# A change to a kernel

A Trainium2 kernel in raw Bass. Each change is traced through the code before it is run; then its result is given, and at the end why.

## The inputs

From the reference program:

~~~python
kernel_name = 'mk_metaformer_d1_conv_nhwc512_r4_fe1062'
_drawn_inputs = setup_inputs
def setup_inputs(seed: int=0):
    np.random.seed(seed)
    _w = jnp.asarray
    def _rec_inputs():
        import jax
        import jax.numpy as jnp
        _gk = jax.random.key(seed)
        x = -0.000125 + 0.9999 * jax.random.normal(jax.random.fold_in(_gk, 1), (16, 16, 16, 128), jnp.float32)
        return x
    x = _rec_inputs()
    def _L0_conv_setup():
        import jax, jax.numpy as jnp
        import numpy as np
        B, H, W, C = (16, 16, 16, 128)
        DIM, VDIM = (64, 64)
        key = jax.random.key(seed)
        ks = jax.random.split(key, 5)
        s = 0.02
        return {'x': jax.random.normal(ks[0], (B, H, W, C), jnp.float32), 'Wq': jax.random.normal(ks[1], (C, DIM), jnp.float32) * s, 'bq': jnp.zeros((DIM,), jnp.float32), 'Wk': jax.random.normal(ks[2], (C, VDIM), jnp.float32) * s, 'bk': jnp.zeros((VDIM,), jnp.float32), 'Wv': jax.random.normal(ks[3], (C, VDIM), jnp.float32) * s, 'bv': jnp.zeros((VDIM,), jnp.float32), 'Wr': jax.random.normal(ks[4], (DIM, C), jnp.float32) * s, 'br': jnp.zeros((C,), jnp.float32)}
    _L0_conv_all = _L0_conv_setup()
    _L0_conv_in = {k: v for k, v in _L0_conv_all.items() if k in ('Wq', 'bq', 'Wk', 'bk', 'Wv', 'bv', 'Wr', 'br')}
    del _L0_conv_all
    def _L0_ffn_setup():
        import jax, jax.numpy as jnp
        import numpy as np
        NUM_EXPERTS = 8
        TOP_K = 2
        key = jax.random.key(seed)
        ks = jax.random.split(key, 6)
        B, S, D, F, E = (2, 512, 128, 384, NUM_EXPERTS)
        scale = 0.02
        return {'x': jax.random.normal(ks[0], (B, S, D), dtype=jnp.float32), 'Wg': jax.random.normal(ks[1], (D, E), dtype=jnp.float32) * scale, 'W1': jax.random.normal(ks[2], (E, D, F), dtype=jnp.float32) * scale, 'W2': jax.random.normal(ks[3], (E, F, D), dtype=jnp.float32) * scale, 'W3': jax.random.normal(ks[4], (E, D, F), dtype=jnp.float32) * scale, 'b3': jax.random.normal(ks[5], (E, F), dtype=jnp.float32) * scale}
    _L0_ffn_all = _L0_ffn_setup()
    _L0_ffn_in = {k: v for k, v in _L0_ffn_all.items() if k in ('Wg', 'W1', 'W2', 'W3', 'b3')}
    del _L0_ffn_all
    return {'x': x, 'L0_conv_Wq': _L0_conv_in['Wq'], 'L0_conv_bq': _L0_conv_in['bq'], 'L0_conv_Wk': _L0_conv_in['Wk'], 'L0_conv_bk': _L0_conv_in['bk'], 'L0_conv_Wv': _L0_conv_in['Wv'], 'L0_conv_bv': _L0_conv_in['bv'], 'L0_conv_Wr': _L0_conv_in['Wr'], 'L0_conv_br': _L0_conv_in['br'], 'L0_ffn_Wg': _L0_ffn_in['Wg'], 'L0_ffn_W1': _L0_ffn_in['W1'], 'L0_ffn_W2': _L0_ffn_in['W2'], 'L0_ffn_W3': _L0_ffn_in['W3'], 'L0_ffn_b3': _L0_ffn_in['b3']}
def setup_inputs(seed=0):
    import zlib
    import numpy as np
    out = dict(_drawn_inputs(seed))
    spreads = {'L0_conv_bq': (0.0, 0.8),
     'L0_conv_bk': (0.0, 0.8),
     'L0_conv_bv': (0.0, 0.8),
     'L0_conv_br': (0.0, 0.1)}
    factors = {'L0_conv_Wq': 8.0,
     'L0_conv_Wk': 8.0,
     'L0_conv_Wv': 8.0,
     'L0_conv_Wr': 8.0,
     'L0_ffn_Wg': 8.0,
     'L0_ffn_W1': 7.884,
     'L0_ffn_W2': 7.832,
     'L0_ffn_W3': 7.863,
     'L0_ffn_b3': 8.0}
    for name, (base, spread) in spreads.items():
        noise = np.random.default_rng([zlib.crc32(name.encode()), seed]).standard_normal(out[name].shape)
        drawn = base * np.exp(spread * noise) if base else spread * noise
        out[name] = jnp.asarray(drawn.astype(out[name].dtype))
    for name, factor in factors.items():
        out[name] = (out[name] * factor).astype(out[name].dtype)
    return out
~~~

## The kernel

This version passes the check below. Parts that the changes do not touch are left out, as marked.

~~~python
from contextlib import ExitStack
import concourse.bass as bass
from concourse import mybir
F32 = mybir.dt.float32
F32R = mybir.dt.float32r
BF16 = mybir.dt.bfloat16
I32 = mybir.dt.int32
U32 = mybir.dt.uint32
ALU = mybir.AluOpType
ACT = mybir.ActivationFunctionType
AX = mybir.AxisListType
P = 128
LN_C_EPS = 1e-6
LN_T_EPS = 1e-5
def ds(start, size):
    return slice(start, start + size) if isinstance(start, int) else bass.ds(start, size)
class Step:
    def __init__(self, pair, offset):
        self.pair, self.offset = pair, offset
        self.par = offset % 2
        self.half = pair + offset // 2
        self.n = pair * 2 + offset
    def shift(self, k):
        return Step(self.pair, self.offset + k)
class Slot:
    def __init__(self, rnd, offset, ring, tiles):
        self.rnd, self.offset, self.size, self.tiles = rnd, offset, ring, tiles
        self.n = rnd * ring + offset
        self.par = offset % 2
        self.ring = offset % ring
        self.round = rnd + offset // ring
    def shift(self, k):
        return Slot(self.rnd, self.offset + k, self.size, self.tiles)
    def has(self, k):
        return not isinstance(self.n, int) or 0 <= self.n + k < self.tiles
def build(nc, x, Wq, bq, Wk, bk, Wv, bv, Wr, br, Wg, W1, W2, W3, b3, out):
    B, H, W, C = x.shape
    TOK = B * H * W
    NT = TOK // P
    DIM = Wq.shape[1]
    VDIM = Wk.shape[1]
    E, _, F = W1.shape
    TPU = 4
    NU = NT // TPU
    IMG = H * W
    K = 2
    KF = F // P
    REGION = TOK + P
    NS = (K * TOK + E * (P - 1)) // P
    SPARE = NS - K * TOK // P
    ROW = P + 2
    RING = 10
    DEST, WEIGHT = P, P + 1
# ... lines 54 to 56 left out
    sorted_rows = nc.dram_tensor("sorted_rows", [E * REGION + SPARE * P, ROW], F32)
    result_rows = nc.dram_tensor("result_rows", [K * TOK + (E + SPARE) * P, P], F32)
    with ExitStack() as ctx:
        def sb(name, shape, dt=F32):
            return ctx.enter_context(nc.sbuf_tensor(name, shape, dt))
        def sem(name):
            return ctx.enter_context(nc.semaphore(name))
        bank = [ctx.enter_context(nc.psum_tensor(f"bank{i}", [P, 512], F32)) for i in range(8)]
        ident = sb("ident", [P, P])
        earlier = sb("earlier", [P, P], BF16)
# ... lines 67 to 79 left out
        bq_col = sb("bq_col", [DIM, 1])
        wr = sb("wr", [DIM, C])
        br_all = sb("br_all", [P, C])
        wq_t = sb("wq_t", [DIM, C])
        wqr = sb("wqr", [P, C])
        bq_wide = sb("bq_wide", [DIM, P])
        bqr = sb("bqr", [P, C])
        wg = sb("wg", [P, E])
        w_all = sb("w_all", [P, E, 3, F])
        w_hi = sb("w_hi", [P, E, 3, F], F32R)
        w_lo = sb("w_lo", [P, E, 3, F], F32R)
        b3_all = sb("b3_all", [P, E, F])
        x_all = sb("x_all", [P, NT, C])
        x1_all = x_all
        stats = sb("stats", [P, 2, TPU, 6])
        mean_var = sb("mean_var", [P, 2, TPU, 2])
        var_eps = sb("var_eps", [P, 2, TPU])
        power = sb("power", [P, 2, TPU])
        rstd = sb("rstd", [P, 2, TPU])
        shift = sb("shift", [P, 2, TPU])
        xn = [sb(f"xn{i}", [P, TPU, C]) for i in range(2)]
        xn_t = sb("xn_t", [P, TPU * P])
# ... lines 102 to 137 left out
        slot_expert = sb("slot_expert", [1, NS], I32)
        xs = [sb(f"xs{i}", [P, ROW]) for i in range(RING)]
        xs_hi = [sb(f"xs_hi{i}", [P, P], F32R) for i in range(2)]
        xs_lo = [sb(f"xs_lo{i}", [P, P], F32R) for i in range(2)]
        silu_h = [sb(f"silu_h{i}", [P, F]) for i in range(2)]
        gate = [sb(f"gate{i}", [P, F]) for i in range(2)]
        act_rows = [sb(f"act_rows{i}", [P, F]) for i in range(2)]
        act_hi = [sb(f"act_hi{i}", [P, F], F32R) for i in range(2)]
        act_lo = [sb(f"act_lo{i}", [P, F], F32R) for i in range(2)]
        w_flat = w_all[:].rearrange("p e j f -> p (e j f)")
        UC = TPU * C
        ys = [w_flat[:, 8 * UC + i * P:8 * UC + (i + 1) * P] for i in range(RING)]
        y0 = [w_flat[:, (0 + i) * UC:(1 + i) * UC] for i in range(2)]
        y1 = [w_flat[:, (2 + i) * UC:(3 + i) * UC] for i in range(2)]
        half_sum = [w_flat[:, (4 + i) * UC:(5 + i) * UC] for i in range(2)]
        res = [w_flat[:, (6 + i) * UC:(7 + i) * UC] for i in range(2)]
        pool_consts = sem("pool_consts")
        dve_consts = sem("dve_consts")
        small_in = sem("small_in")
        expert_in = sem("expert_in")
        w_hi_ready = sem("w_hi_ready")
        w_lo_ready = sem("w_lo_ready")
        wq_t_ps = sem("wq_t_ps")
# ... lines 161 to 204 left out
        waited_dve = sem("waited_dve")
        waited_pool = sem("waited_pool")
        waited_pe = sem("waited_pe")
        counts_ps = sem("counts_ps")
# ... lines 209 to 211 left out
        xs_in = [sem(f"xs_in{i}") for i in range(RING)]
        xst_ps = sem("xst_ps")
        xs_hi_ready = sem("xs_hi_ready")
        xs_lo_ready = sem("xs_lo_ready")
        h_ps = sem("h_ps")
        g_ps = sem("g_ps")
        silu_ready = sem("silu_ready")
        gate_ready = sem("gate_ready")
        act_ready = sem("act_ready")
        actt_ps = sem("actt_ps")
        act_hi_ready = sem("act_hi_ready")
        act_lo_ready = sem("act_lo_ready")
        y_ps = sem("y_ps")
        y_sb = sem("y_sb")
        y_out = [sem(f"y_out{i}") for i in range(RING)]
        y_in = [sem(f"y_in{i}") for i in range(2)]
        half_ready = sem("half_ready")
        res_ready = sem("res_ready")
        out_done = [sem(f"out_done{i}") for i in range(2)]
        POOL_CONSTS = 7
        EXPERT_LOADS = 16 * (3 + KF)
        SCATTERS = K * TPU
        block = ctx.enter_context(nc.Block())
        def at_least(eng, semaphore, value):
            if not (isinstance(value, int) and value <= 0):
                eng.wait_ge(semaphore, value)
        def wait_in_front(eng, own, *waits):
            for semaphore, value in waits:
                eng.wait_ge(semaphore, value)
            eng.sem_inc(own, 1)
        class units:
            @staticmethod
            def has(u):
                return not isinstance(u.n, int) or 0 <= u.n < NU
            @staticmethod
            def upto(n):
                return min(n, NU) if isinstance(n, int) else n
            @staticmethod
            def read(n):
                return [] if isinstance(n, int) and n <= 0 else [(rstd_ready, n), (shift_ready, n)]
        def run_units(eng, iteration):
            for i in range(-1, 2):
                iteration(Step(0, i))
            with eng.Fori(1, NU // 2 - 1) as q:
                iteration(Step(q, 0))
                iteration(Step(q, 1))
            for i in range(NU - 2, NU + 1):
                iteration(Step(0, i))
        def run_slots(eng, step, before=None):
            if before is not None:
                before(Slot(0, 0, RING, NS))
            rounds = (NS - 1) // RING
            for o in range(RING):
                step(Slot(0, o, RING, NS))
            with eng.Fori(1, rounds) as q:
                for o in range(RING):
                    step(Slot(q, o, RING, NS))
            for n in range(rounds * RING, NS + 2):
                step(Slot(0, n, RING, NS))
        @block.sync
        def _(sp):
            def load_x(u):
                at_least(sp, x_in[u.par], u.half * 16)
                sp.dma_start(x_all[:, ds(u.n * TPU, TPU), :].rearrange("p (b s) c -> p b (s c)", s=2),
                             x_tok[:, ds(u.n * 2, 2), :]).then_inc(x_in[u.par], 16)
            load_x(Step(0, 0))
            load_x(Step(0, 1))
            with sp.Fori(1, NU // 2) as q:
                load_x(Step(q, 0))
                load_x(Step(q, 1))
            sp.dma_start(w_all[:, :, 0, :], W1.rearrange("e c f -> c e f")).then_inc(expert_in, 16)
            sp.dma_start(w_all[:, :, 1, :], W3.rearrange("e c f -> c e f")).then_inc(expert_in, 16)
            for k in range(KF):
                sp.dma_start(w_all[:, :, 2, k * C:(k + 1) * C],
# ... lines 286 to 292 left out
            def free_rows(u):
                sp.wait_ge(scattered[u.par], u.half * (16 * SCATTERS) + 16 * SCATTERS)
                sp.sem_inc(rows_free, 1)
            sp.sem_inc(rows_free, 2)
# ... lines 297 to 300 left out
            for e in range(E):
                n_rows = sp.value_load(count_i[0:1, e:e + 1], min_val=0, max_val=TOK)
                sp.dma_start(sorted_rows[ds(n_rows + e * REGION, P), :], pad_rows[:, e, :]).then_inc(pads_in, 16)
            sp.wait_ge(pads_in, 16 * (E + SPARE))
            for i in range(2):
                sp.wait_ge(scattered[i], 16 * SCATTERS * (NU // 2))
            sp.wait_ge(table_ready, 1)
            def load_rows(q, b):
                s = q * RING + b
                at_least(sp, y_out[b], q * 16)
                first = sp.value_load(slot_row[0:1, ds(s, 1)], min_val=0, max_val=E * REGION + (SPARE - 1) * P)
                sp.dma_start(xs[b][:], sorted_rows[ds(first, P), :]).then_inc(xs_in[b], 16)
            for b in range(RING):
                load_rows(0, b)
# ... lines 315 to 319 left out
            for b in range(RING):
                sp.wait_ge(y_out[b], 16 * ((NS - b + RING - 1) // RING))
            def load_results(u):
                at_least(sp, res_ready, u.n - 1)
                for k, y in ((0, y0), (1, y1)):
                    src = result_rows[ds(u.n * TPU * P + k * TOK, TPU * P), :]
                    sp.dma_start(y[u.par][:].rearrange("p (b m) -> p b m", b=2),
                                 src.rearrange("(b p s) c -> p b (s c)", p=P, s=2)).then_inc(y_in[u.par], 16)
# ... lines 328 to 333 left out
        def _(pe):
            def weights_product():
                nc.tensor.transpose(bank[4][0:DIM, 0:P], wq[:], ident[:]).then_inc(wq_t_ps, 1)
                pe.wait_ge(wq_t_sb, 1)
                nc.tensor.matmul(bank[5][:, 0:C], wq_t[:], wr[:], start=True, stop=True).then_inc(wqr_ps, 1)
                pe.wait_ge(bq_wide_ready, 1)
                nc.tensor.matmul(bank[6][:, 0:C], bq_wide[:], wr[:], start=True, stop=True).then_inc(wqr_ps, 1)
            def transpose_xn(u):
                pe.wait_ge(xn_ready, u.n + 1)
                at_least(pe, xnt_sb, u.n)
                for t in range(TPU):
                    last = nc.tensor.transpose(bank[0][:, t * P:(t + 1) * P], xn[u.par][:, t, :], ident[:])
                last.then_inc(xnt_ps, 1)
            def project_kv(u):
                pe.wait_ge(xnt_sb, u.n + 1)
                at_least(pe, exp_done, u.n)
                nc.tensor.matmul(bank[1][:], wkv[:], xn_t[:], start=True, stop=True).then_inc(kv_ps, 1)
            def transpose_probs(u):
                wait_in_front(pe, waited_pe, (probs_ready, u.n + 1), *([(pk_sb, u.n)] if units.has(u.shift(-1)) else []))
                for t in range(TPU):
                    last = nc.tensor.transpose(bank[2][:, t * VDIM:(t + 1) * VDIM],
                                               probs[u.par][0:VDIM, t // 2, (t % 2) * P:(t % 2 + 1) * P],
                                               ident[0:VDIM, 0:VDIM])
                last.then_inc(pk_ps, 1)
            def weigh_tokens(u):
                pe.wait_ge(pk_sb, u.n + 1)
                at_least(pe, mix_sb, u.n)
                for m in range(2):
                    for s in range(2):
                        last = nc.tensor.matmul(bank[3][:, m * VDIM:(m + 1) * VDIM], xn[u.par][:, 2 * m + s, :],
                                                pk[:, 2 * m + s, :], start=(s == 0), stop=(s == 1))
                last.then_inc(xk_ps, 1)
            def mix_channels(u):
                pe.wait_ge(xk_sb, u.n + 1)
                at_least(pe, wqr_sb, 2)
                for m in range(2):
                    last = nc.tensor.matmul(bank[3][VDIM:P, P + m * C:P + (m + 1) * C],
                                            xk[:, m * VDIM:(m + 1) * VDIM], wqr[:], start=True, stop=True)
                last.then_inc(mix_ps, 1)
            def attend(u):
                pe.wait_ge(mix_sb, u.n + 1)
                at_least(pe, x1_ready, u.n)
                for t in range(TPU):
                    m, s = t // 2, t % 2
                    o = bank[4][:, t * C:(t + 1) * C]
                    last = nc.tensor.matmul(o, probs[u.par][VDIM:P, m, s * P:(s + 1) * P],
                                            mix[VDIM:P, m * C:(m + 1) * C], start=True, stop=True)
                last.then_inc(attn_ps, 1)
            def transpose_tn(u):
                pe.wait_ge(tn_ready, u.n + 1)
                at_least(pe, tnt_sb, u.n)
                for t in range(TPU):
                    last = nc.tensor.transpose(bank[5][:, t * P:(t + 1) * P], row_buf[u.par][:, t, 0, 0:C], ident[:])
                last.then_inc(tnt_ps, 1)
            def route(u):
                pe.wait_ge(tnt_sb, u.n + 1)
                at_least(pe, rows_ready, u.n)
                for t in range(TPU):
                    last = nc.tensor.matmul(bank[6][:, t * E:(t + 1) * E], tn_t[:, t * P:(t + 1) * P], wg[:],
                                            start=True, stop=True)
                last.then_inc(logits_ps, 1)
# ... lines 395 to 407 left out
            def iteration(i):
# ... lines 409 to 420 left out
                if units.has(old):
                    route(old)
                    rank(old)
            pe.wait_ge(small_in, 16 * 9)
            pe.wait_ge(pool_consts, POOL_CONSTS)
            weights_product()
            run_units(pe, iteration)
            pe.wait_ge(rows_ready, NU)
            nc.tensor.matmul(bank[7][:, 0:E], all_ones[:], seen[:], start=True, stop=True).then_inc(counts_ps, 1)
            pe.wait_ge(table_ready, 1)
            pe.wait_ge(w_lo_ready, E)
            def transpose_rows(s, b):
                pe.wait_ge(xs_in[b], 16 * s.round + 16)
                at_least(pe, xs_lo_ready, s.n)
                nc.tensor.transpose(bank[0][:, 0:P], xs[b][:, 0:P], ident[:]).then_inc(xst_ps, 1)
            def expert(w, e, j):
                return w[:, ds(e, 1), j, :].rearrange("p a f -> p (a f)")
            def up(s):
                e = pe.value_load(slot_expert[0:1, ds(s.n, 1)], min_val=0, max_val=E - 1)
                hi, lo = xs_hi[s.par][:], xs_lo[s.par][:]
                pe.wait_ge(xs_hi_ready, s.n + 1)
                at_least(pe, silu_ready, s.n - 1)
                at_least(pe, gate_ready, s.n - 1)
                for j in range(2):
                    o = bank[1 + 2 * j + s.par][:, 0:F]
                    nc.tensor.matmul(o, hi, expert(w_hi, e, j), start=True, stop=False)
                    nc.tensor.matmul(o, hi, expert(w_lo, e, j), start=False, stop=False)
                pe.wait_ge(xs_lo_ready, s.n + 1)
                for j in range(2):
                    o = bank[1 + 2 * j + s.par][:, 0:F]
                    nc.tensor.matmul(o, lo, expert(w_hi, e, j), start=False, stop=True).then_inc((h_ps, g_ps)[j], 1)
            def transpose_act(s):
                pe.wait_ge(act_ready, s.n + 1)
                at_least(pe, act_lo_ready, s.n - 1)
                for k in range(KF):
                    last = nc.tensor.transpose(bank[5 + s.par][:, k * P:(k + 1) * P],
                                               act_rows[s.par][:, k * P:(k + 1) * P], ident[:])
                last.then_inc(actt_ps, 1)
            def down(s):
                e = pe.value_load(slot_expert[0:1, ds(s.n, 1)], min_val=0, max_val=E - 1)
                pe.wait_ge(act_hi_ready, s.n + 1)
                at_least(pe, y_sb, s.n)
                terms = [(act_hi, w_hi), (act_hi, w_lo), (act_lo, w_hi)]
                for i, (a, w) in enumerate(terms):
                    if a is act_lo:
                        pe.wait_ge(act_lo_ready, s.n + 1)
                    for k in range(KF):
                        last = nc.tensor.matmul(bank[7][:, 0:C], a[s.par][:, k * P:(k + 1) * P],
                                                w[:, ds(e, 1), 2, k * C:(k + 1) * C].rearrange("p a c -> p (a c)"),
                                                start=(i == 0 and k == 0), stop=(i == 2 and k == KF - 1))
                last.then_inc(y_ps, 1)
            def step(s):
                if s.has(1):
                    transpose_rows(s.shift(1), s.shift(1).ring)
                if s.has(0):
                    up(s)
                if s.has(-1):
                    transpose_act(s.shift(-1))
                if s.has(-2):
                    down(s.shift(-2))
            run_slots(pe, step, lambda s: transpose_rows(s, 0))
        @block.scalar
        def _(act):
            for dst, src in ((wkv[:, 0:VDIM], Wk), (wkv[:, VDIM:P], Wv), (wq[:], Wq), (wr[:], Wr), (wg[:], Wg),
                             (bkv[0:VDIM, :], bk.unsqueeze(1)), (bkv[VDIM:P, :], bv.unsqueeze(1)),
                             (bq_col[:], bq.unsqueeze(1)), (br_all[:], br.partition_broadcast(P))):
                act.dma_start(dst, src).then_inc(small_in, 16)
            def copy_products():
                act.wait_ge(wq_t_ps, 1)
                nc.scalar.activation(wq_t[:], bank[4][0:DIM, 0:P], ACT.Copy).then_inc(wq_t_sb, 1)
                act.wait_ge(wqr_ps, 2)
                nc.scalar.activation(wqr[:], bank[5][:, 0:C], ACT.Copy).then_inc(wqr_sb, 1)
                nc.scalar.activation(bqr[:], bank[6][:, 0:C], ACT.Copy).then_inc(wqr_sb, 1)
            def normalise_x(u):
                act.wait_ge(shift_ready, u.n + 1)
                at_least(act, xk_ps, u.n - 1)
                for t in range(TPU):
                    last = nc.scalar.activation(xn[u.par][:, t, :],
                                                x_all[:, ds(u.n * TPU + t, 1), :].rearrange("p a c -> p (a c)"),
                                                ACT.Identity, bias=shift[:, 0, t:t + 1], scale=rstd[:, 0, t:t + 1])
                last.then_inc(xn_ready, 1)
            def copy_xnt(u):
                act.wait_ge(xnt_ps, u.n + 1)
                at_least(act, kv_ps, u.n)
                nc.scalar.activation(xn_t[:], bank[0][:], ACT.Copy).then_inc(xnt_sb, 1)
            def exp_kv(u):
                act.wait_ge(kv_bias, u.n + 1)
                at_least(act, probs_ready, u.n)
                for m in range(2):
                    last = nc.scalar.activation(exps[:, m, :], bank[1][:, m * IMG:(m + 1) * IMG], ACT.Exp,
                                                bias=exp_bias[:, m:m + 1], accum_out=exp_sum[:, m:m + 1])
                last.then_inc(exp_done, 1)
            def copy_pk(u):
                act.wait_ge(pk_ps, u.n + 1)
                at_least(act, xk_ps, u.n)
                nc.scalar.activation(pk[:], bank[2][:, 0:TPU * VDIM].rearrange("p (t v) -> p t v", t=TPU),
                                     ACT.Copy).then_inc(pk_sb, 1)
            def copy_xk(u):
                act.wait_ge(xk_ps, u.n + 1)
                at_least(act, mix_ps, u.n)
                nc.scalar.activation(xk[:], bank[3][:, 0:P], ACT.Copy).then_inc(xk_sb, 1)
            def normalise_t(u):
                act.wait_ge(shift_ready, u.n + 3)
                act.wait_ge(rows_free, u.n + 1)
                for t in range(TPU):
                    last = nc.scalar.activation(
                        row_buf[u.par][:, t, :, 0:C],
                        x1_all[:, ds(u.n * TPU + t, 1), :].broadcast_to([P, K, C]),
                        ACT.Identity, bias=shift[:, 1, t:t + 1], scale=rstd[:, 1, t:t + 1])
                last.then_inc(tn_ready, 1)
            def copy_tnt(u):
                act.wait_ge(tnt_ps, u.n + 1)
                at_least(act, logits_ps, u.n)
                nc.scalar.activation(tn_t[:], bank[5][:], ACT.Copy).then_inc(tnt_sb, 1)
            def round_weights(u):
                act.wait_ge(expert_in, EXPERT_LOADS)
                nc.scalar.activation(w_hi[:, ds(u.n, 1), :, :].rearrange("p a j f -> p (a j f)"),
                                     w_all[:, ds(u.n, 1), :, :].rearrange("p a j f -> p (a j f)"),
                                     ACT.Copy).then_inc(w_hi_ready, 1)
            def exp_gap(u):
                act.wait_ge(gap_ready, u.n + 1)
                nc.scalar.activation(gap_exp[:], gap[:], ACT.Exp).then_inc(gap_exp_ready, 1)
            def iteration(i):
                new, old = i.shift(1), i.shift(-1)
                if units.has(i):
                    copy_pk(i)
                    copy_xk(i)
# ... lines 548 to 555 left out
                if units.has(new):
                    exp_kv(new)
                if units.has(old):
                    exp_gap(old)
                    round_weights(old)
            copy_products()
            run_units(act, iteration)
            def copy_rows_t(s):
                act.wait_ge(xst_ps, s.n + 1)
                at_least(act, g_ps, s.n - 1)
                at_least(act, xs_lo_ready, s.n - 1)
                nc.scalar.activation(xs_hi[s.par][:], bank[0][:, 0:P], ACT.Copy).then_inc(xs_hi_ready, 1)
            def silu(s):
                act.wait_ge(h_ps, s.n + 1)
                at_least(act, act_ready, s.n - 1)
                nc.scalar.activation(silu_h[s.par][:], bank[1 + s.par][:, 0:F], ACT.Silu).then_inc(silu_ready, 1)
            def copy_act_t(s):
                act.wait_ge(actt_ps, s.n + 1)
                at_least(act, y_ps, s.n - 1)
                nc.scalar.activation(act_hi[s.par][:], bank[5 + s.par][:, 0:F], ACT.Copy).then_inc(act_hi_ready, 1)
            def scale_result(s):
                act.wait_ge(y_ps, s.n + 1)
                at_least(act, y_out[s.ring], s.round * 16)
                nc.scalar.activation(ys[s.ring][:], bank[7][:, 0:C], ACT.Copy,
                                     scale=xs[s.ring][:, WEIGHT:WEIGHT + 1]).then_inc(y_sb, 1)
            def step(s):
                if s.has(1):
                    copy_rows_t(s.shift(1))
                if s.has(-2):
                    copy_act_t(s.shift(-2))
                if s.has(0):
                    silu(s)
                if s.has(-2):
                    scale_result(s.shift(-2))
            run_slots(act, step, copy_rows_t)
            def store(u):
                act.wait_ge(res_ready, u.n + 1)
                act.dma_start(out_tok[:, ds(u.n * 2, 2), :],
                              res[u.par][:].rearrange("p (b m) -> p b m", b=2)).then_inc(out_done[u.par], 16)
# ... lines 595 to 600 left out
        def _(dve):
# ... lines 602 to 611 left out
            def after(ins, semaphore, value):
                ins.then_inc(semaphore, 1)
                dve.wait_ge(semaphore, value)
            def stats_of_x(u):
                wait_in_front(dve, waited_dve, (x_in[u.par], u.half * 16 + 16))
                for t in range(TPU):
                    last = nc.vector.bn_stats(stats[:, 0, t, :],
                                              x_all[:, ds(u.n * TPU + t, 1), :].rearrange("p a c -> p (a c)"))
                last.then_inc(bn_c_steps, 1)
                wait_in_front(dve, waited_dve, (bn_c_steps, u.n * 2 + 1), *units.read(u.n))
                for t in range(TPU):
                    last = nc.vector.bn_aggr(mean_var[:, 0, t, :], stats[:, 0, t, :])
                last.then_inc(bn_c_steps, 1)
# ... lines 625 to 634 left out
            def find_shift(m):
                dve.wait_ge(rstd_ready, m.n + 1)
                at_least(dve, xn_ready, units.upto(m.n))
                at_least(dve, tn_ready, m.n - 2)
                nc.vector.scalar_tensor_tensor(out=shift[:], in0=mean_var[:, :, :, 0], scalar=-1.0, in1=rstd[:],
                                               op0=ALU.mult, op1=ALU.mult).then_inc(shift_ready, 1)
            def add_br(u):
                dve.wait_ge(xn_ready, u.n + 1)
                nc.vector.tensor_tensor(x1_all[:, ds(u.n * TPU, TPU), :], x_all[:, ds(u.n * TPU, TPU), :],
                                        br_all[:].unsqueeze(1).broadcast_to([P, TPU, C]),
                                        ALU.add).then_inc(x_br_ready, 1)
            def add_mix_bias(u):
                dve.wait_ge(mix_ps, u.n + 1)
                at_least(dve, attn_ps, u.n)
                nc.vector.tensor_tensor(mix[VDIM:P, :].rearrange("p (m c) -> p m c", m=2),
                                        bank[3][VDIM:P, P:P + 2 * C].rearrange("p (m c) -> p m c", m=2),
                                        bqr[VDIM:P, :].unsqueeze(1).broadcast_to([VDIM, 2, C]),
                                        ALU.add).then_inc(mix_sb, 1)
            def max_kv(u):
                dve.wait_ge(kv_ps, u.n + 1)
                after(nc.vector.tensor_reduce(col_max[:], bank[1][:].rearrange("p (m n) -> p m n", m=2), AX.X,
                                              ALU.max), max_steps, u.n * 2 + 1)
                after(nc.vector.tensor_scalar(neg_max[:], col_max[:], bkv[:, 0:1], -1.0, ALU.add, ALU.mult),
                      max_steps, u.n * 2 + 2)
                nc.vector.tensor_scalar(exp_bias[:], neg_max[:], bkv[:, 0:1], None, ALU.add).then_inc(kv_bias, 1)
            def normalise_probs(u):
                dve.wait_ge(exp_done, u.n + 1)
                after(nc.vector.reciprocal(inv_sum[:], exp_sum[:]), sum_steps, u.n + 1)
                at_least(dve, attn_ps, u.n - 1)
                for m in range(2):
                    last = nc.vector.tensor_scalar(probs[u.par][:, m, :], exps[:, m, :], inv_sum[:, m:m + 1], None, ALU.mult)
                last.then_inc(probs_ready, 1)
            def add_x(u):
                dve.wait_ge(attn_ps, u.n + 1)
                dve.wait_ge(x_br_ready, u.n + 1)
                nc.vector.tensor_tensor(x1_all[:, ds(u.n * TPU, TPU), :],
                                        bank[4][:].rearrange("p (t c) -> p t c", t=TPU),
                                        x1_all[:, ds(u.n * TPU, TPU), :], ALU.add).then_inc(x1_ready, 1)
            def choose(u):
                wait_in_front(dve, waited_dve, (logits_ps, u.n + 1))
                for t in range(TPU):
                    last = nc.vector.max(top[:, t, :], bank[6][:, t * E:(t + 1) * E])
                after(last, pick_steps, u.n * 3 + 1)
                nc.vector.tensor_tensor(gap[:], top[:, :, 1], top[:, :, 0], ALU.subtract).then_inc(gap_ready, 1)
                for t in range(TPU):
                    last = nc.vector.max_index(top_idx[:, t, :], top[:, t, :], bank[6][:, t * E:(t + 1) * E])
                after(last, pick_steps, u.n * 3 + 2)
                after(nc.vector.tensor_tensor(
                    chosen[:], iota_e[:].unsqueeze(1).unsqueeze(1).broadcast_to([P, K, TPU, E]),
                    top_idx[:, :, 0:K].rearrange("p t k -> p k t").unsqueeze(3).broadcast_to([P, K, TPU, E]),
                    ALU.is_equal), pick_steps, u.n * 3 + 3)
                nc.vector.tensor_tensor(member[:], chosen[:, 0], chosen[:, 1], ALU.add).then_inc(member_ready, 1)
            def split_weights(u):
                dve.wait_ge(w_hi_ready, u.n + 1)
                nc.vector.tensor_tensor(w_lo[:, ds(u.n, 1), :, :].rearrange("p a j f -> p (a j f)"),
                                        w_all[:, ds(u.n, 1), :, :].rearrange("p a j f -> p (a j f)"),
                                        w_hi[:].bitcast(F32)[:, ds(u.n, 1), :, :].rearrange("p a j f -> p (a j f)"),
                                        ALU.subtract).then_inc(w_lo_ready, 1)
            def weigh_and_place(u):
                rows_i = row_buf[u.par][:].bitcast(I32)
                dve.wait_ge(rows_free, u.n + 1)
                nc.vector.tensor_copy(rows_i[:, :, :, DEST], dest_ids[:, ds(u.n * TPU, TPU), :])
                dve.wait_ge(gap_exp_ready, u.n + 1)
                after(nc.vector.tensor_scalar(gap_den[:], gap_exp[:], 1.0, None, ALU.add), weight_steps, u.n * 2 + 1)
                after(nc.vector.reciprocal(row_buf[u.par][:, :, 0, WEIGHT], gap_den[:]), weight_steps, u.n * 2 + 2)
                nc.vector.tensor_tensor(row_buf[u.par][:, :, 1, WEIGHT], gap_exp[:], row_buf[u.par][:, :, 0, WEIGHT],
                                        ALU.mult)
                dve.wait_ge(rank_ps, u.n + 1)
                after(nc.vector.tensor_tensor(place[:], bank[7][:, 0:TPU * E].rearrange("p (t e) -> p t e", e=E),
                                              region[:].unsqueeze(1).broadcast_to([P, TPU, E]), ALU.add),
                      place_steps, u.n * 3 + 1)
                after(nc.vector.tensor_tensor(place_of[:].rearrange("p (k t) e -> p k t e", k=K), chosen[:],
                                              place[:].unsqueeze(1).broadcast_to([P, K, TPU, E]), ALU.mult),
                      place_steps, u.n * 3 + 2)
                with nc.allow_low_precision("whole numbers below 2^24, and sums of up to four ones"):
                    nc.vector.tensor_reduce(position[u.par][:], place_of[:], AX.X, ALU.add)
                    after(nc.vector.tensor_reduce(member_sum[:], member[:].rearrange("p t e -> p e t"), AX.X, ALU.add),
                          place_steps, u.n * 3 + 3)
                nc.vector.tensor_tensor(seen[:], seen[:], member_sum[:], ALU.add).then_inc(rows_ready, 1)
            def iteration(i):
                new, old = i.shift(1), i.shift(-1)
# ... lines 716 to 739 left out
            def link(ins):
                chain[0] += 1
                after(ins, table_steps, chain[0])
# ... lines 743 to 762 left out
            nc.vector.scalar_tensor_tensor(out=slot_row[:], in0=slot_in[:], scalar=float(P), in1=slot_base[:],
                                           op0=ALU.mult, op1=ALU.add).then_inc(table_ready, 1)
            dve.wait_ge(table_ready, 1)
            dve.wait_ge(expert_in, EXPERT_LOADS)
            def gated(s):
                e = dve.value_load(slot_expert[0:1, ds(s.n, 1)], min_val=0, max_val=E - 1)
                dve.wait_ge(g_ps, s.n + 1)
                nc.vector.tensor_tensor(gate[s.par][:], bank[3 + s.par][:, 0:F],
                                        b3_all[:, ds(e, 1), :].rearrange("p a f -> p (a f)"),
                                        ALU.add).then_inc(gate_ready, 1)
                dve.wait_ge(gate_ready, s.n + 1)
                dve.wait_ge(silu_ready, s.n + 1)
                at_least(dve, actt_ps, s.n - 1)
                nc.vector.tensor_tensor(act_rows[s.par][:], silu_h[s.par][:], gate[s.par][:],
                                        ALU.mult).then_inc(act_ready, 1)
            def split_rows(s):
                dve.wait_ge(xs_hi_ready, s.n + 1)
                at_least(dve, g_ps, s.n - 1)
                nc.vector.tensor_tensor(xs_lo[s.par][:], bank[0][:, 0:P], xs_hi[s.par][:].bitcast(F32),
                                        ALU.subtract).then_inc(xs_lo_ready, 1)
            def split_act(s):
                dve.wait_ge(act_hi_ready, s.n + 1)
                at_least(dve, y_ps, s.n - 1)
                nc.vector.tensor_tensor(act_lo[s.par][:], bank[5 + s.par][:, 0:F], act_hi[s.par][:].bitcast(F32),
                                        ALU.subtract).then_inc(act_lo_ready, 1)
            def step(s):
                if s.has(1):
                    split_rows(s.shift(1))
                if s.has(-2):
                    split_act(s.shift(-2))
                if s.has(0):
                    gated(s)
            run_slots(dve, step, split_rows)
            def combine(u):
                dve.wait_ge(y_in[u.par], u.half * 32 + 32)
                nc.vector.tensor_tensor(half_sum[u.par][:], y0[u.par][:], y1[u.par][:], ALU.add).then_inc(half_ready, 1)
                dve.wait_ge(half_ready, u.n + 1)
                at_least(dve, out_done[u.par], u.half * 16)
                nc.vector.tensor_tensor(res[u.par][:], half_sum[u.par][:],
                                        x1_all[:, ds(u.n * TPU, TPU), :].rearrange("p t c -> p (t c)"),
                                        ALU.add).then_inc(res_ready, 1)
            combine(Step(0, 0))
            combine(Step(0, 1))
# ... lines 806 to 809 left out
        def _(pool):
            nc.gpsimd.memset(ident[:], 0.0)
            nc.gpsimd.memset(earlier[:], 1.0)
            nc.gpsimd.memset(pad_rows[:], 0.0).then_inc(pool_steps, 1)
            pool.wait_ge(pool_steps, 1)
            nc.gpsimd.affine_select(out=ident[:], in_=ident[:], compare_op=ALU.not_equal, fill=1.0, base=0,
                                    pattern=[[-1, P]], channel_multiplier=1).then_inc(pool_consts, 1)
            nc.gpsimd.affine_select(out=earlier[:], in_=earlier[:], compare_op=ALU.is_gt, fill=0.0, base=0,
                                    pattern=[[1, P]], channel_multiplier=-1).then_inc(pool_consts, 1)
            nc.gpsimd.iota(iota_ei[:], [[1, E]], base=0, channel_multiplier=0).then_inc(pool_consts, 1)
            nc.gpsimd.iota(region_i[:], [[REGION, E]], base=0, channel_multiplier=0).then_inc(pool_consts, 1)
            nc.gpsimd.iota(dest_ids[:].rearrange("p (b s) k -> p b s k", s=2), [[2 * P, NT // 2], [1, 2], [TOK, K]],
                           base=0, channel_multiplier=2).then_inc(pool_consts, 1)
            nc.gpsimd.iota(iota_si[:], [[1, NS]], base=0, channel_multiplier=0).then_inc(pool_consts, 1)
            nc.gpsimd.iota(pad_rows[:].bitcast(I32)[:, :, DEST], [[P, E + SPARE]], base=K * TOK,
                           channel_multiplier=1).then_inc(pool_consts, 1)
            def scatter_rows(u):
                wait_in_front(pool, waited_pool, (tn_ready, u.n + 1), (rows_ready, u.n + 1))
                for k in range(K):
                    for t in range(TPU):
                        c = k * TPU + t
                        nc.gpsimd.indirect_dma_start(
                            out=sorted_rows.ap(),
                            out_offset=bass.IndirectOffsetOnAxis(ap=position[u.par][:, c:c + 1], axis=0),
                            in_=row_buf[u.par][:, t, k, :], in_offset=None).then_inc(scattered[u.par], 16)
            def find_rstd(m):
                if units.has(m):
                    pool.wait_ge(bn_c_steps, m.n * 2 + 2)
                at_least(pool, bn_t_steps, (m.n - 1) * 2)
                at_least(pool, xn_ready, units.upto(m.n))
                at_least(pool, tn_ready, m.n - 2)
                nc.gpsimd.tensor_tensor(var_eps[:], mean_var[:, :, :, 1], eps[:], ALU.add).then_inc(power_steps, 1)
                pool.wait_ge(power_steps, m.n + 1)
                nc.gpsimd.tensor_tensor(rstd[:], var_eps[:], power[:], ALU.pow).then_inc(rstd_ready, 1)
            def iteration(i):
                find_rstd(i.shift(1))
                if units.has(i.shift(-2)):
                    scatter_rows(i.shift(-2))
            pool.wait_ge(dve_consts, 1)
            run_units(pool, iteration)
            scatter_rows(Step(0, NU - 1))
            def scatter_results(s):
                wait_in_front(pool, waited_pool, (y_sb, s.n + 1))
                nc.gpsimd.indirect_dma_start(
                    out=result_rows.ap(),
                    out_offset=bass.IndirectOffsetOnAxis(ap=xs[s.ring][:].bitcast(I32)[:, DEST:DEST + 1], axis=0),
                    in_=ys[s.ring][:], in_offset=None).then_inc(y_out[s.ring], 16)
            with pool.Fori(0, NS // RING) as q:
                for o in range(RING):
                    scatter_results(Slot(q, o, RING, NS))
            for n in range(NS // RING * RING, NS):
                scatter_results(Slot(0, n, RING, NS))
INPUTS = ("x", "L0_conv_Wq", "L0_conv_bq", "L0_conv_Wk", "L0_conv_bk", "L0_conv_Wv", "L0_conv_bv", "L0_conv_Wr",
          "L0_conv_br", "L0_ffn_Wg", "L0_ffn_W1", "L0_ffn_W2", "L0_ffn_W3", "L0_ffn_b3")
def kernel(**inputs):
    import numpy as np
    import concourse.bacc as bacc
    from concourse.bass_utils import run_bass_kernel_spmd
    nc = bacc.Bacc("TRN2", target_bir_lowering=False, num_devices=1)
    arrays, args = {}, []
    for name in INPUTS:
        a = np.ascontiguousarray(inputs[name])
        arrays[f"{name}_dram"] = a
        args.append(nc.dram_tensor(f"{name}_dram", a.shape, mybir.dt.from_np(a.dtype), kind="ExternalInput").ap())
    out = nc.dram_tensor("out_dram", inputs["x"].shape, F32, kind="ExternalOutput").ap()
# ... lines 875 to 878 left out
~~~

## The check

Each version is built for the chip and then run in the instruction-level simulator with its race detector on. The run must end, and the outputs must be finite and agree with the reference within bounds. A version can fail by a data race, a semaphore race, a deadlock, NaN or inf, wrong values, a read of memory that it has not written, or a refusal by the build. The simulator fills memory that was never written with NaN and refuses most reads of bytes that still belong to an earlier tile.

## Change 1, to the kernel above

~~~diff
--- before.py
+++ after.py
@@ -86,8 +86,8 @@
         bqr = sb("bqr", [P, C])
         wg = sb("wg", [P, E])
         w_all = sb("w_all", [P, E, 3, F])
-        w_hi = sb("w_hi", [P, E, 3, F], F32R)
-        w_lo = sb("w_lo", [P, E, 3, F], F32R)
+        w_up = sb("w_up", [P, E, 2, 2, F], F32R)
+        w_down = sb("w_down", [P, E, KF, 2, C], F32R)
         b3_all = sb("b3_all", [P, E, F])
         x_all = sb("x_all", [P, NT, C])
         x1_all = x_all
@@ -147,6 +147,7 @@
         w_flat = w_all[:].rearrange("p e j f -> p (e j f)")
         UC = TPU * C
         ys = [w_flat[:, 8 * UC + i * P:8 * UC + (i + 1) * P] for i in range(RING)]
+        y_parts = [sb(f"y_parts{i}", [P, 2, C]) for i in range(2)]
         y0 = [w_flat[:, (0 + i) * UC:(1 + i) * UC] for i in range(2)]
         y1 = [w_flat[:, (2 + i) * UC:(3 + i) * UC] for i in range(2)]
         half_sum = [w_flat[:, (4 + i) * UC:(5 + i) * UC] for i in range(2)]
@@ -223,6 +224,7 @@
         act_lo_ready = sem("act_lo_ready")
         y_ps = sem("y_ps")
         y_sb = sem("y_sb")
+        y_sum = sem("y_sum")
         y_out = [sem(f"y_out{i}") for i in range(RING)]
         y_in = [sem(f"y_in{i}") for i in range(2)]
         half_ready = sem("half_ready")
@@ -429,56 +431,48 @@
             nc.tensor.matmul(bank[7][:, 0:E], all_ones[:], seen[:], start=True, stop=True).then_inc(counts_ps, 1)
             pe.wait_ge(table_ready, 1)
             pe.wait_ge(w_lo_ready, E)
-            def transpose_rows(s, b):
-                pe.wait_ge(xs_in[b], 16 * s.round + 16)
-                at_least(pe, xs_lo_ready, s.n)
-                nc.tensor.transpose(bank[0][:, 0:P], xs[b][:, 0:P], ident[:]).then_inc(xst_ps, 1)
-            def expert(w, e, j):
-                return w[:, ds(e, 1), j, :].rearrange("p a f -> p (a f)")
-            def up(s):
-                e = pe.value_load(slot_expert[0:1, ds(s.n, 1)], min_val=0, max_val=E - 1)
-                hi, lo = xs_hi[s.par][:], xs_lo[s.par][:]
-                pe.wait_ge(xs_hi_ready, s.n + 1)
-                at_least(pe, silu_ready, s.n - 1)
-                at_least(pe, gate_ready, s.n - 1)
-                for j in range(2):
-                    o = bank[1 + 2 * j + s.par][:, 0:F]
-                    nc.tensor.matmul(o, hi, expert(w_hi, e, j), start=True, stop=False)
-                    nc.tensor.matmul(o, hi, expert(w_lo, e, j), start=False, stop=False)
+            def load_expert(s):
+                return pe.value_load(slot_expert[0:1, ds(s.n, 1)], min_val=0, max_val=E - 1)
+            def transpose_rows(s):
+                pe.wait_ge(xs_in[s.ring], 16 * s.round + 16)
+                nc.tensor.transpose(bank[0][:, 0:P], xs[s.ring][:, 0:P], ident[:]).then_inc(xst_ps, 1)
+            def up(s, e):
                 pe.wait_ge(xs_lo_ready, s.n + 1)
                 for j in range(2):
+                    w = [w_up[:, ds(e, 1), j, half, :].rearrange("p a f -> p (a f)") for half in range(2)]
                     o = bank[1 + 2 * j + s.par][:, 0:F]
-                    nc.tensor.matmul(o, lo, expert(w_hi, e, j), start=False, stop=True).then_inc((h_ps, g_ps)[j], 1)
+                    nc.tensor.matmul(o, xs_hi[s.par][:], w[0], start=True, stop=False)
+                    nc.tensor.matmul(o, xs_lo[s.par][:], w[0], start=False, stop=False)
+                    nc.tensor.matmul(o, xs_hi[s.par][:], w[1], start=False, stop=True).then_inc((h_ps, g_ps)[j], 1)
             def transpose_act(s):
                 pe.wait_ge(act_ready, s.n + 1)
-                at_least(pe, act_lo_ready, s.n - 1)
                 for k in range(KF):
                     last = nc.tensor.transpose(bank[5 + s.par][:, k * P:(k + 1) * P],
                                                act_rows[s.par][:, k * P:(k + 1) * P], ident[:])
                 last.then_inc(actt_ps, 1)
-            def down(s):
-                e = pe.value_load(slot_expert[0:1, ds(s.n, 1)], min_val=0, max_val=E - 1)
-                pe.wait_ge(act_hi_ready, s.n + 1)
+            def down(s, e):
+                pe.wait_ge(act_lo_ready, s.n + 1)
                 at_least(pe, y_sb, s.n)
-                terms = [(act_hi, w_hi), (act_hi, w_lo), (act_lo, w_hi)]
-                for i, (a, w) in enumerate(terms):
-                    if a is act_lo:
-                        pe.wait_ge(act_lo_ready, s.n + 1)
-                    for k in range(KF):
-                        last = nc.tensor.matmul(bank[7][:, 0:C], a[s.par][:, k * P:(k + 1) * P],
-                                                w[:, ds(e, 1), 2, k * C:(k + 1) * C].rearrange("p a c -> p (a c)"),
-                                                start=(i == 0 and k == 0), stop=(i == 2 and k == KF - 1))
+                for k in range(KF):
+                    w = w_down[:, ds(e, 1), k, :, :].rearrange("p a h c -> p (a h c)")
+                    nc.tensor.matmul(bank[7][:, 0:2 * C], act_hi[s.par][:, k * P:(k + 1) * P], w,
+                                     start=(k == 0), stop=False)
+                    last = nc.tensor.matmul(bank[7][:, 0:C], act_lo[s.par][:, k * P:(k + 1) * P], w[:, 0:C],
+                                            start=False, stop=(k == KF - 1))
                 last.then_inc(y_ps, 1)
+            experts = {}
             def step(s):
+                if s.has(0):
+                    experts[s.offset] = load_expert(s)
+                    up(s, experts[s.offset])
                 if s.has(1):
-                    transpose_rows(s.shift(1), s.shift(1).ring)
-                if s.has(0):
-                    up(s)
+                    transpose_rows(s.shift(1))
                 if s.has(-1):
                     transpose_act(s.shift(-1))
                 if s.has(-2):
-                    down(s.shift(-2))
-            run_slots(pe, step, lambda s: transpose_rows(s, 0))
+                    old = s.shift(-2)
+                    down(old, experts[old.offset] if old.offset in experts else load_expert(old))
+            run_slots(pe, step, transpose_rows)
         @block.scalar
         def _(act):
             for dst, src in ((wkv[:, 0:VDIM], Wk), (wkv[:, VDIM:P], Wv), (wq[:], Wq), (wr[:], Wr), (wg[:], Wg),
@@ -534,8 +528,11 @@
                 nc.scalar.activation(tn_t[:], bank[5][:], ACT.Copy).then_inc(tnt_sb, 1)
             def round_weights(u):
                 act.wait_ge(expert_in, EXPERT_LOADS)
-                nc.scalar.activation(w_hi[:, ds(u.n, 1), :, :].rearrange("p a j f -> p (a j f)"),
-                                     w_all[:, ds(u.n, 1), :, :].rearrange("p a j f -> p (a j f)"),
+                nc.scalar.activation(w_up[:, ds(u.n, 1), :, 0, :].rearrange("p a j f -> p (a j) f"),
+                                     w_all[:, ds(u.n, 1), 0:2, :].rearrange("p a j f -> p (a j) f"),
+                                     ACT.Copy).then_inc(w_hi_ready, 1)
+                nc.scalar.activation(w_down[:, ds(u.n, 1), :, 0, :].rearrange("p a k c -> p (a k) c"),
+                                     w_all[:, ds(u.n, 1), 2, :].rearrange("p a (k c) -> p (a k) c", k=KF),
                                      ACT.Copy).then_inc(w_hi_ready, 1)
             def exp_gap(u):
                 act.wait_ge(gap_ready, u.n + 1)
@@ -575,8 +572,9 @@
                 nc.scalar.activation(act_hi[s.par][:], bank[5 + s.par][:, 0:F], ACT.Copy).then_inc(act_hi_ready, 1)
             def scale_result(s):
                 act.wait_ge(y_ps, s.n + 1)
-                at_least(act, y_out[s.ring], s.round * 16)
-                nc.scalar.activation(ys[s.ring][:], bank[7][:, 0:C], ACT.Copy,
+                at_least(act, y_sum, s.n - 1)
+                nc.scalar.activation(y_parts[s.par][:].rearrange("p a c -> p (a c)"),
+                                     bank[7][:, 0:2 * C], ACT.Copy,
                                      scale=xs[s.ring][:, WEIGHT:WEIGHT + 1]).then_inc(y_sb, 1)
             def step(s):
                 if s.has(1):
@@ -685,10 +683,14 @@
                     ALU.is_equal), pick_steps, u.n * 3 + 3)
                 nc.vector.tensor_tensor(member[:], chosen[:, 0], chosen[:, 1], ALU.add).then_inc(member_ready, 1)
             def split_weights(u):
-                dve.wait_ge(w_hi_ready, u.n + 1)
-                nc.vector.tensor_tensor(w_lo[:, ds(u.n, 1), :, :].rearrange("p a j f -> p (a j f)"),
-                                        w_all[:, ds(u.n, 1), :, :].rearrange("p a j f -> p (a j f)"),
-                                        w_hi[:].bitcast(F32)[:, ds(u.n, 1), :, :].rearrange("p a j f -> p (a j f)"),
+                dve.wait_ge(w_hi_ready, u.n * 2 + 2)
+                nc.vector.tensor_tensor(w_up[:, ds(u.n, 1), :, 1, :].rearrange("p a j f -> p (a j) f"),
+                                        w_all[:, ds(u.n, 1), 0:2, :].rearrange("p a j f -> p (a j) f"),
+                                        w_up[:].bitcast(F32)[:, ds(u.n, 1), :, 0, :].rearrange("p a j f -> p (a j) f"),
+                                        ALU.subtract)
+                nc.vector.tensor_tensor(w_down[:, ds(u.n, 1), :, 1, :].rearrange("p a k c -> p (a k) c"),
+                                        w_all[:, ds(u.n, 1), 2, :].rearrange("p a (k c) -> p (a k) c", k=KF),
+                                        w_down[:].bitcast(F32)[:, ds(u.n, 1), :, 0, :].rearrange("p a k c -> p (a k) c"),
                                         ALU.subtract).then_inc(w_lo_ready, 1)
             def weigh_and_place(u):
                 rows_i = row_buf[u.par][:].bitcast(I32)
@@ -849,12 +851,18 @@
             run_units(pool, iteration)
             scatter_rows(Step(0, NU - 1))
             def scatter_results(s):
-                wait_in_front(pool, waited_pool, (y_sb, s.n + 1))
+                pool.wait_ge(y_sb, s.n + 1)
+                at_least(pool, y_out[s.ring], s.round * 16)
+                nc.gpsimd.tensor_tensor(ys[s.ring][:], y_parts[s.par][:, 0, :], y_parts[s.par][:, 1, :],
+                                        ALU.add).then_inc(y_sum, 1)
+                wait_in_front(pool, waited_pool, (y_sum, s.n + 1))
                 nc.gpsimd.indirect_dma_start(
                     out=result_rows.ap(),
                     out_offset=bass.IndirectOffsetOnAxis(ap=xs[s.ring][:].bitcast(I32)[:, DEST:DEST + 1], axis=0),
                     in_=ys[s.ring][:], in_offset=None).then_inc(y_out[s.ring], 16)
-            with pool.Fori(0, NS // RING) as q:
+            for o in range(RING):
+                scatter_results(Slot(0, o, RING, NS))
+            with pool.Fori(1, NS // RING) as q:
                 for o in range(RING):
                     scatter_results(Slot(q, o, RING, NS))
             for n in range(NS // RING * RING, NS):
~~~

### Trace

1. The diff, hunk by hunk.
 - `w_hi`/`w_lo` become `w_up` [P,E,2,2,F] and `w_down` [P,E,KF,2,C], both F32R.
 - `y_parts` is new: two SBUF tiles [P,2,C].
 - `y_sum` is a new semaphore.
 - PE slot phase: `up` waits only on `xs_lo_ready`; `transpose_rows` loses its `xs_lo_ready` wait and `transpose_act` its `act_lo_ready` wait; `up` now comes before `transpose_rows`; `down` writes bank 7 columns 0:256; expert values are kept in `experts`.
 - `round_weights` issues two ACT copies, each incrementing `w_hi_ready`.
 - `scale_result` writes `y_parts` and waits on `y_sum` instead of `y_out`.
 - `split_weights` issues two subtracts with one increment.
 - `scatter_results` adds a Pool addition into `ys`, with `y_out` and `y_sum` waits; round 0 is peeled.

2. Constants. TOK = 4096, NT = 32, NU = 8, E = 8, KF = 3. NS = (8192 + 1016)//128 = 71, SPARE = 7, RING = 10. `rounds` = 7: PE, ACT and DVE unroll 0..9, loop q = 1..6 over 10..69, then take n = 70, 71, 72. Pool unrolls 0..9, loops q = 1..6, then takes n = 70. All 71 slots are scattered once.

3. Space. The old weight pair took 2·8·3·384·4 = 73728 bytes per partition. The new one takes 49152 + 24576 = 73728. Growth is 2·256·4 = 2048 bytes for `y_parts`. Several declarations are left out, so a total cannot be formed.

4. Are the split weights written completely? `w_up[:, e, :, 0, :]` receives `w_all[:, e, 0:2, :]` (W1, W3), and half 1 receives the difference. `w_down[:, e, k, 0, :]` receives columns k·128 of j = 2. Shapes are [P,2,384] and [P,3,128] on both sides. The merges in `(a j)` and `(a k)` join a size-1 dimension, and the former `expert` merged a size-1 dimension of stride 3F the same way. Producers still write F32R, so the matmul operands remain rounded.

5. Counts on `w_hi_ready`. Expert 0 raises it to 2 and DVE waits for 0·2+2 = 2; expert 7 gives 16 against 7·2+2 = 16. Both increments come from ACT, a strict FIFO by the Trainium skill's TensorE page. Does one `w_lo_ready` increment cover both subtracts? The first, into `w_up`, precedes the second on DVE, whose queue is also strict FIFO, and the second does not read the first's result. PE waits for `w_lo_ready` ≥ 8 before any slot. `iteration` on DVE is partly left out; the once-per-unit call is fixed by that count of E.

6. Bank 0 without its `xs_lo_ready` wait. Can `transpose_rows(s+1)` overwrite it while slot s is being read? In step s, `up(s)` first waits `xs_lo_ready` ≥ s+1. That increment sits on `split_rows(s)`, which itself waited for `xs_hi_ready` ≥ s+1. Both readers are done. For s = 0 the preceding `transpose_rows(0)` has no slot reader to respect, and step 0 waits for 1 before slot 1 is transposed. At s = 69 the value is 70 before slot 70; at 70 nothing more is transposed.

7. Banks 1 to 4 in `up(s)` without `silu_ready` and `gate_ready`. The earlier users are `silu(s-2)` and `gated(s-2)`. PE step s-1 ran `transpose_act(s-2)`, waiting for `act_ready` ≥ s-1. The multiply that raises it came after DVE waits on `gate_ready` and `silu_ready` at s-1. Slot 2 meets `act_ready` ≥ 1 in step 1; slot 12 meets 11. Both reads are finished.

8. Banks 5 and 6 without the `act_lo_ready` wait. `transpose_act(m)` runs in step m+1; step m ended with `down(m-2)`, waiting for `act_lo_ready` ≥ m-1. `split_act(m-2)` is the last reader of that bank, following `copy_act_t(m-2)` through `act_hi_ready`. For m = 2, step 2's `down(0)` waits for 1. The reuse is ordered.

9. Operand reuse. `copy_rows_t(s)` and `split_rows(s)` wait `g_ps` ≥ s-1. The g increment is on the j = 1 matmul that reads `xs_hi` last, and matmuls complete in program order. `act_hi`/`act_lo` reuse waits for `y_ps` ≥ s-1, whose increment is on the final matmul of `down`.

10. Does the new order deadlock? PE step s, `up(s)`, needs `split_rows(s)`, which DVE runs first in its step s-1, and `xst_ps` ≥ s+1, given in PE step s-1. PE then issues `transpose_rows(s+1)`. `transpose_act(s-1)` needs `gated(s-1)`, which needs `g_ps` s and `silu(s-1)`, both reachable. `down(s-2)` needs `split_act(s-2)`, in DVE step s after `split_rows(s+1)`, whose transpose PE has already issued. ACT `scale_result(s-2)` needs `y_sum` ≥ s-3, that is Pool's slot s-4, which needs only `y_sb` ≥ s-3 and an older scatter. Every dependency points backwards.

11. `experts`. In the loop, o = 0 and 1 look up offsets -2 and -1, absent, so `load_expert` reads slots 10q-2 and 10q-1. At o = 2 the key 0 was overwritten in this same trip at o = 0. In the tail, 68 and 69 are absent and loaded; 70 is present from n = 70. No value from an earlier trip is used. The loads follow the `table_ready` wait.

12. Bank 7. k = 0: `act_hi` × [hi|lo] with start writes columns 0:256 and sets their bits; `act_lo` × hi adds into 0:128. Later k accumulate in both halves. Columns 0:128 hold hi·hi + lo·hi, columns 128:256 hold hi·lo; their sum has the three former terms. Columns 128:256 never see stop=True: does that matter? The Trainium skill's PSUM page says `last_mm` has no observable effect and that a synchronised read is allowed. ACT reads after `y_ps`, and the next start waits for `y_sb` ≥ s. Output is 1024 bytes, inside one bank. `up` keeps one start per bank.

13. `y_parts`. ACT writes all 256 columns and raises `y_sb`; Pool waits for s+1 before reading. Slot 2 rewrites tile 0 after `y_sum` ≥ 1, slot 12 after ≥ 11, slot 70 after ≥ 69. Each names completion of the sum two slots back. Operands are fp32 SBUF, legal for GpSimd. Scaling both halves by the same per-row weight preserves the sum.

14. `ys` on Pool. Slot 10 waits `y_out[0]` ≥ 16, slot 70 `y_out[0]` ≥ 112: seven previous scatters (0,10,…,60), 7·16 = 112. Each scatter is issued only after the previous one on that semaphore completed, so increments do not mix. The DMA waits for `y_sum` ≥ s+1. `ys` lies at w_flat 4096..5375 of 9216; prior reads of `w_all` are ordered through `w_lo_ready`, PE, `y_ps`, `y_sb` to Pool. `y0` to `res` end at 4096.

15. `xs[b]` reload. SP waits for `y_out[b]`, raised by the scatter after `y_sb`, hence after ACT's WEIGHT read and PE's transpose. The wait removed from ACT protected only `ys`, now covered on Pool.

16. Weighing. No traced place stays open; the residue is the unseen space total and the unstopped half of bank 7. The riskiest new access is PE overwriting banks 1 to 4 in `up`; it is closed by `pe.wait_ge(act_ready, s.n + 1)` in the preceding `transpose_act`. The forecast is a pass.

Verdict before the run: it passes the check (chance of passing: 87 in 100).

### Result

The version passed the check.

## Why change 1 passed

A near version failed with a data race:

~~~text
PsumBankConflict: PSUM bank conflict (core 0): PE WRITE(bank0) and the earlier Activation READ(bank0) both use PSUM bank 0, partitions 0-31, and nothing orders them: the earlier instruction is Activation instruction #149 and engine PE is only synchronized with Activation instructions through #148.
Prior Instruction I-3058 : ACT Activation wait:S[xst_ps]>=1 out=[dt.float32r@xs_hi0_set:[[128, 128], [1, 128]]] in=[dt.float32@bank0_set:[[512, 128], [1, 128]], 0, 1, 0] func=ActivationFunctionType.Copy  update:S[xs_hi_ready]++1
[cut]
~~~

From that version to this one:

~~~diff
--- before.py
+++ after.py
@@ -436,6 +436,5 @@
             def transpose_rows(s):
                 pe.wait_ge(xs_in[s.ring], 16 * s.round + 16)
-                nc.tensor.transpose(bank[0][:, s.par * P:(s.par + 1) * P], xs[s.ring][:, 0:P],
-                                    ident[:]).then_inc(xst_ps, 1)
+                nc.tensor.transpose(bank[0][:, 0:P], xs[s.ring][:, 0:P], ident[:]).then_inc(xst_ps, 1)
             def up(s, e):
                 pe.wait_ge(xs_lo_ready, s.n + 1)
@@ -454,20 +453,19 @@
             def down(s, e):
                 pe.wait_ge(act_lo_ready, s.n + 1)
-                at_least(pe, y_sb, s.n - 1)
-                o = s.par * 2 * C
+                at_least(pe, y_sb, s.n)
                 for k in range(KF):
                     w = w_down[:, ds(e, 1), k, :, :].rearrange("p a h c -> p (a h c)")
-                    nc.tensor.matmul(bank[7][:, o:o + 2 * C], act_hi[s.par][:, k * P:(k + 1) * P], w,
+                    nc.tensor.matmul(bank[7][:, 0:2 * C], act_hi[s.par][:, k * P:(k + 1) * P], w,
                                      start=(k == 0), stop=False)
-                    last = nc.tensor.matmul(bank[7][:, o:o + C], act_lo[s.par][:, k * P:(k + 1) * P], w[:, 0:C],
+                    last = nc.tensor.matmul(bank[7][:, 0:C], act_lo[s.par][:, k * P:(k + 1) * P], w[:, 0:C],
                                             start=False, stop=(k == KF - 1))
                 last.then_inc(y_ps, 1)
             experts = {}
             def step(s):
-                if s.has(1):
-                    transpose_rows(s.shift(1))
                 if s.has(0):
                     experts[s.offset] = load_expert(s)
                     up(s, experts[s.offset])
+                if s.has(1):
+                    transpose_rows(s.shift(1))
                 if s.has(-1):
                     transpose_act(s.shift(-1))
@@ -564,5 +562,5 @@
                 at_least(act, g_ps, s.n - 1)
                 at_least(act, xs_lo_ready, s.n - 1)
-                nc.scalar.activation(xs_hi[s.par][:], bank[0][:, s.par * P:(s.par + 1) * P], ACT.Copy).then_inc(xs_hi_ready, 1)
+                nc.scalar.activation(xs_hi[s.par][:], bank[0][:, 0:P], ACT.Copy).then_inc(xs_hi_ready, 1)
             def silu(s):
                 act.wait_ge(h_ps, s.n + 1)
@@ -577,5 +575,5 @@
                 at_least(act, y_sum, s.n - 1)
                 nc.scalar.activation(y_parts[s.par][:].rearrange("p a c -> p (a c)"),
-                                     bank[7][:, s.par * 2 * C:(s.par + 1) * 2 * C], ACT.Copy,
+                                     bank[7][:, 0:2 * C], ACT.Copy,
                                      scale=xs[s.ring][:, WEIGHT:WEIGHT + 1]).then_inc(y_sb, 1)
             def step(s):
@@ -783,5 +781,5 @@
                 dve.wait_ge(xs_hi_ready, s.n + 1)
                 at_least(dve, g_ps, s.n - 1)
-                nc.vector.tensor_tensor(xs_lo[s.par][:], bank[0][:, s.par * P:(s.par + 1) * P], xs_hi[s.par][:].bitcast(F32),
+                nc.vector.tensor_tensor(xs_lo[s.par][:], bank[0][:, 0:P], xs_hi[s.par][:].bitcast(F32),
                                         ALU.subtract).then_inc(xs_lo_ready, 1)
             def split_act(s):
~~~

The change drops `at_least(pe, xs_lo_ready, s.n)` from `transpose_rows` while bank 0 still serves every slot. What replaces it is order: `step` now runs `up(s, experts[s.offset])` before `transpose_rows(s.shift(1))`. `up` begins with `pe.wait_ge(xs_lo_ready, s.n + 1)`. That increment sits on `split_rows(s)`, which itself waited for `xs_hi_ready` at s+1, so both readers of bank 0 are finished.

The near version transposed slot 1 before `up(0)`, into the other 128 columns of bank 0. Its message names a PE write of bank 0 against an Activation read waiting for `xst_ps>=1`, that is `copy_rows_t(0)`, ordered on PE only through instruction #148 while the read is #149. Disjoint columns did not help. The rule comes from the message (bank 0, partitions 0-31) and agrees with the Trainium skill's PSUM page, which counts bank × quadrant rather than address.

Bank 7 had the same shape there: column halves by parity with `at_least(pe, y_sb, s.n - 1)`, so that wait alone did not order `down(s)` behind `scale_result(s-1)`. Read from the code, another wait did: `down(s)` waits for `act_lo_ready` at s+1, which follows `copy_act_t(s)`, and ScalarE issues that after `scale_result(s-1)` in its FIFO queue. Bank 7 was therefore not a second fault. `at_least(pe, y_sb, s.n)` states the order directly here.

On a chip. No chip run of this version is shown, and a pass in the simulator leaves that open.

The trace in hindsight. The forecast was right. Step 6 decided it, by tying slot s+1's transpose to `xs_lo_ready` at s+1 through `up(s)`; step 12 did the same for bank 7 with `y_sb` ≥ s. Step 16 ranked banks 1 to 4 as riskiest, while the near version broke on bank 0, a place that step 6 had already closed. Step 3 rested on left-out declarations and step 5 partly on the left-out DVE `iteration`. The result settles, for the build and simulator, the space total and the half of bank 7 that no matmul marks with `stop=True`.

To carry over. When a PSUM wait is removed from a TensorE write, find in an instruction issued earlier on the same queue a wait that shows the readers finished (the later reader's semaphore, or one raised behind it), and count conflicts by bank and quadrant: splitting one bank's columns between slots does not replace the wait.
